# A change to a kernel

A Trainium2 kernel in raw Bass. Each change is traced through the code before it is run; then its result is given, and at the end why.

## The inputs

The reference program's inputs, by name, type and shape:

~~~text
L0_attn_hidden_states: float32 [16, 512, 128]
L0_attn_Wq: float32 [128, 128]
L0_attn_bq: float32 [128]
L0_attn_Wk: float32 [128, 128]
L0_attn_bk: float32 [128]
L0_attn_Wv: float32 [128, 128]
L0_attn_bv: float32 [128]
L0_attn_Wo: float32 [128, 128]
L0_attn_bo: float32 [128]
L0_attn_rel_bias: float32 [32, 16]
L0_ffn_W1: float32 [8, 128, 512]
L0_ffn_b1: float32 [8, 512]
L0_ffn_W2: float32 [8, 512, 128]
L0_ffn_b2: float32 [8, 128]
L0_ffn_Wg: float32 [128, 8]
L0_ffn_bg: float32 [8]
~~~

## The kernel

This version passes the check below. Parts that the changes do not touch are left out, as marked.

~~~python
from contextlib import ExitStack
import numpy as np
import concourse.bass as bass
from concourse import mybir
from concourse.alu_op_type import AluOpType as ALU
F32 = mybir.dt.float32
BF16 = mybir.dt.bfloat16
F16 = mybir.dt.float16
I32 = mybir.dt.int32
U32 = mybir.dt.uint32
ACT = mybir.ActivationFunctionType
AXX = mybir.AxisListType.X
P = 128
S = 512
D = 128
H = 16
HD = D // H
T = S // P
BUCKETS = 32
FAR = 59
HALF = 64
NPARTS = 3
STACK = NPARTS * NPARTS * HD
STEPS = (S // HALF - 1) * NPARTS
ROWS1 = STACK + STEPS
ROWS2 = ROWS1 + NPARTS
UH = 8
BW = 2 * HALF - 6
B1W = P + HALF
# ... lines 30 to 36 left out
LN_STEPS = 4 + 3 * NEWTON
E = 8
# ... lines 39 to 54 stand in the diff
        self.i, self.p, self.b = i, p, 2 * i + p
    def next(self, k):
# ... lines 57 to 60 left out
def layer(nc, ctx, nb, io, out):
    sb = lambda name, shape, dt: ctx.enter_context(nc.sbuf_tensor(name, shape, dt))
    pb = lambda name, shape, dt: ctx.enter_context(nc.psum_tensor(name, shape, dt))
# ... lines 64 to 74 stand in the diff
    wo = sb("wo", [P, D], F32)
    bq = sb("bq", [P, 1], F32)
    bqs = sb("bqs", [P, 1], F32)
    bk = sb("bk", [P, 1], F32)
    bv = sb("bv", [P, D], F32)
    bo = sb("bo", [P, D], F32)
# ... lines 81 to 88 stand in the diff
    pt = [sb(f"pt{n}", [P, 4, T, S], F32) for n in range(2)]
    vp = [sb(f"vp{n}", [P, T, H, 32], F32) for n in range(2)]
# ... lines 91 to 94 left out
    x2 = sb("x2", [P, T, D], F32)
    xn = sb("xn", [P, T, D], F32)
    xnt = [sb(f"xnt{n}", [P, S], F32) for n in range(2)]
    q32 = sb("q32", [P, S], F32)
    k32 = sb("k32", [P, S], F32)
# ... lines 100 to 107 left out
    stats, mv, ln_a, ln_y, ln_t = (
        [sb(f"{name}{n}", shape, F32) for n in range(2)]
        for name, shape in (("stats", [P, T, 6]), ("mv", [P, T, 2]), ("ln_a", [P, T]), ("ln_y", [P, T]), ("ln_t", [P, T])))
# ... lines 111 to 115 left out
    dsel = sb("dsel", [STEPS, H], F32)
    wg = sb("wg", [P, E], F32)
# ... lines 118 to 144 stand in the diff
    tab_off = q32[:, ntiles:2 * ntiles].bitcast(I32)
# ... lines 146 to 152 stand in the diff
    misc = pb("misc", [P, S], F32)
    bias_scr = dram("bias_scr", (P, H, S), F32)
# ... lines 155 to 198 stand in the diff
    bias_ps = sem("bias_ps")
    bias_sb = sem("bias_sb")
# ... lines 201 to 212 left out
    misc_free = sem("misc_free")
# ... lines 214 to 237 left out
    rows_set = sem("rows_set")
# ... lines 239 to 241 left out
    chosen_set = sem("chosen_set")
    slots_set = sem("slots_set")
    dispatched = sem("dispatched")
# ... lines 245 to 248 left out
    brow_in = sem("brow_in")
    dummy_set = sem("dummy_set")
    base_set = sem("base_set")
    w_in = sem("w_in")
    table_chain = sem("table_chain")
    pads_set = sem("pads_set")
    padded = sem("padded")
    tables_set = sem("tables_set")
    xg_in = [sem(f"xg_in{n}") for n in range(DEEP)]
    meta_set = sem("meta_set")
    xgt_full = sem("xgt_full")
    xgt_set = sem("xgt_set")
    h_full = sem("h_full")
# ... lines 262 to 278 stand in the diff
    TAIL = ["gate_a", "rank_a", "out", "rowst", "gate_b", "rank_b"]
# ... lines 280 to 293 left out
        before = len(PROLOGUE) + sum(len(slot_jobs(b)) for b in range(min(seq.b, nb)))
# ... lines 295 to 312 left out
    def unit_buf(seq, h):
        return 2 * seq.p + h // UH
# ... lines 315 to 346 stand in the diff
        pe.wait_ge(bcol_set, 2)
        pe.wait_ge(tables_set, 1)
# ... lines 349 to 389 stand in the diff
            act.wait_ge(xgt_full, n + 1)
            at_least(act, h_full, n - 1, n - 2)
            nc.scalar.copy(xgt[k % 2], xgtp[k % 2]).then_inc(xgt_set, 1)
# ... lines 393 to 405 stand in the diff
                if left > 2:
# ... lines 407 to 514 stand in the diff
                sp.wait_ge(xn_set, seq.b - 1)
            sp.dma_start(xin[seq.p][:], io["x"][bass.ds(seq.b, 1)].rearrange("o (t p) d -> p (o t) d", p=P)).then_inc(x_in[seq.p], 16)
# ... lines 517 to 521 left out
        def load_stack(seq, half):
# ... lines 523 to 527 left out
            for i in range(NPARTS):
                for j in range(NPARTS):
                    r = HD * (NPARTS * i + j)
                    for dst, which, part in ((qst, 0, i), (kst, 1, j)):
                        src = qk_scr[seq.p][which, part].rearrange("(h d) s -> d h s", d=HD)
                        sp.dma_start(dst[buf][r:r + HD], src[:, UH * half:UH * half + UH, :]).then_inc(stack_in[buf], 16)
        def store_ctx(seq, g):
            sp.wait_ge(ctx_copied, 4 * seq.b + g + 1)
            sp.dma_start(ctx_scr[seq.p][g], ctxu[g % 2][:]).then_inc(ctx_out[g % 2], 16)
# ... lines 537 to 543 stand in the diff
                         (wo[:], io["wo"]), (bq[:], io["bq"].rearrange("(p o) -> p o", o=1)),
                         (bk[:], io["bk"].rearrange("(p o) -> p o", o=1)),
# ... lines 546 to 548 left out
            sp.dma_start(dst, src).then_inc(consts_in, 16)
        for buf in range(4):
            sp.dma_start(kst[buf][STACK:ROWS2], io["kstatic"].rearrange("r (o s) -> r o s", o=1).to_broadcast((ROWS2 - STACK, UH, S))).then_inc(static_in, 16)
        sp.wait_ge(bias_sb, H)
        sp.dma_start(bias_scr, bias_rows).then_inc(bias_out, 16)
        for half in range(2):
            sp.wait_ge(steps_set, half + 1)
            for buf in (half, half + 2):
                sp.dma_start(qst[buf][STACK:ROWS1], steprows).then_inc(steps_out, 16)
        sp.wait_ge(bias_out, 16)
# ... lines 559 to 564 stand in the diff
        for half in range(2):
            load_stack(Seq(0, 0), half)
# ... lines 567 to 570 left out
        sp.dma_start(b_scr[:, 0:E * DFF].rearrange("s (p f) -> p s f", p=P), bcols[:, :, 0:nb1]).then_inc(bcol_out, 16)
# ... lines 572 to 629 left out
    def _(pe):
# ... lines 631 to 653 left out
        def job_out(seq, count):
            open_misc(count)
            pe.wait_ge(ctxt_set, seq.b + 1)
            for t in range(T):
                mm = nc.tensor.matmul(misc[:, D * t:D * t + D], ctxt[:, P * t:P * t + P], wo[:], start=True, stop=True)
            mm.then_inc(misc_full, 1)
        def job_rowst(seq, count):
# ... lines 661 to 667 stand in the diff
            for t in range(T):
                mm = nc.tensor.matmul(misc[:, E * t:E * t + E], rowst[:, P * t:P * t + P], wg[:], start=True, stop=True)
            mm.then_inc(misc_full, 1)
        def job_rank(seq, count):
# ... lines 672 to 685 stand in the diff
            if h % UH == 0 and tiles[0] == 0:
                uses = 18 * 16
                pe.wait_ge(stack_in[buf], uses * (seq.i + 1))
# ... lines 689 to 713 left out
        def weigh_values(seq, h):
# ... lines 715 to 720 left out
            for c in range(4):
                mm = nc.tensor.matmul(pvp[32 * c:32 * c + 32, :], vp[seq.p][:, t, 4 * (h // 4) + c, :],
                                      pt[par][:, c, t, :], start=(t == 0), stop=(t == T - 1))
            mm.then_inc(pv_done, 1)
        pe.wait_ge(bias_consts_in, 48)
        banks = [s2p[0][:, 0, :], s2p[0][:, 1, :], s2p[1][:, 0, :], s2p[1][:, 1, :]]
# ... lines 727 to 733 stand in the diff
            k = PROLOGUE.index(f"xt{n}") + 1
# ... lines 735 to 895 left out
        experts_functions(act)
# ... lines 897 to 908 stand in the diff
            link(ins).then_inc(stats_seen, 1)
            for t in range(T):
                ins = nc.vector.bn_aggr(mv[n][:, t, :], stats[n][:, t, :])
# ... lines 912 to 956 left out
        def ln2_apply(seq, half):
# ... lines 958 to 967 stand in the diff
        GATE_STEPS = 10
        def take_top(seq, count):
            link = chain_of(gate_chain, GATE_STEPS * seq.b)
            dve.wait_ge(misc_full, count)
            nc.vector.tensor_tensor(logits[:], misc[:, 0:T * E].rearrange("p (t e) -> p t e", t=T),
                                    bg[:].rearrange("p (o e) -> p o e", o=1).to_broadcast((P, T, E)), ALU.add).then_inc(misc_free, 1)
            dve.wait_ge(misc_free, count).then_inc(logits_seen, 1)
            for t in range(T):
                ins = nc.vector.max(top[:, t, :], logits[:, t, :])
            link(ins)
            nc.vector.tensor_tensor(gate_d[:], top[:, :, 1], top[:, :, 0], ALU.subtract).then_inc(gate_diff, 1)
        def choose(seq):
            link = chain_of(gate_chain, GATE_STEPS * seq.b + 1)
            for t in range(T):
                ins = nc.vector.max_index(topi[:, t, :], top[:, t, :], logits[:, t, :])
            link(ins)
            link(nc.vector.tensor_copy(choice[:], topi[:, :, 0:TOPK]))
            link(nc.vector.tensor_tensor(
# ... lines 986 to 992 stand in the diff
            def step(k, ins):
# ... lines 994 to 1013 stand in the diff
        def add_v_bias(seq, count):
# ... lines 1015 to 1017 left out
            nc.vector.tensor_tensor(vp[seq.p][:, :, :, 0:HD], misc[:].rearrange("p (t h d) -> p t h d", t=T, h=H),
                                    bv[:].rearrange("p (o h d) -> p o h d", o=1, h=H).to_broadcast((P, T, H, HD)),
                                    ALU.add).then_inc(misc_free, 1)
# ... lines 1021 to 1033 left out
        def take_maxima(seq, h, tiles=range(T)):
# ... lines 1035 to 1044 left out
        def add_residual(seq, count):
# ... lines 1046 to 1049 left out
            nc.vector.tensor_tensor(x2[:].rearrange("p t d -> p (t d)"), misc[:], xres[:].rearrange("p t d -> p (t d)"),
                                    ALU.add).then_inc(misc_free, 1)
        chain = [0]
        def link(ins):
            chain[0] += 1
            ins.then_inc(bias_chain, 1)
# ... lines 1056 to 1063 stand in the diff
        delta = bias_rows[0:STEPS, :, 0]
# ... lines 1065 to 1071 left out
        for half in range(2):
            if half:
                dve.wait_ge(steps_out, 32)
            for hh in range(UH):
                h = UH * half + hh
# ... lines 1077 to 1083 stand in the diff
        link(nc.vector.tensor_scalar(band2[:], toep2, 1.0 / BIAS_SCALE, None, ALU.mult))
        link(nc.vector.scalar_tensor_tensor(toep2[HALF:P], toep2[HALF:P], 1.0 / BIAS_SCALE, band2[HALF:P], ALU.mult, ALU.subtract))
        link(nc.vector.tensor_scalar(band1[:], toep1, 1.0 / BIAS_SCALE, None, ALU.mult))
        link(nc.vector.memset(band1[0:HALF, :, P:B1W], 0.0))
        nc.vector.tensor_scalar(band2[HALF:P], toep2[HALF:P], LOW_SCALE, None, ALU.mult).then_inc(band_set, 1)
# ... lines 1089 to 1160 left out
        for half in range(2):
# ... lines 1162 to 1168 left out
    def _(pool):
# ... lines 1170 to 1172 left out
        def split(seq, k, count, src, parts):
# ... lines 1174 to 1179 left out
            pool.tensor_tensor(rest[:], src[:], parts[:, 0, :], ALU.subtract).then_inc(parts_chain, 1)
# ... lines 1181 to 1183 left out
            pool.tensor_tensor(parts[:, 2, :], rest[:], parts[:, 1, :], ALU.subtract).then_inc(qk_parts, 1)
        def add_out_bias(seq):
            pool.wait_ge(xres_in, 16 * (seq.b + 1))
# ... lines 1187 to 1197 stand in the diff
        def split_biases():
            nb1 = E * DFF // P
            pool.wait_ge(bcol_in, 32)
            steps = 0
            for src, lo, hi in ((b1col, 0, nb1), (b2col, nb1, (E * DFF + E * D) // P)):
                r = brest[:, 0:hi - lo]
                for n, (o, i0, i1) in enumerate(((bcols[:, 0, lo:hi], src[:], None), (r, src[:], bcols[:, 0, lo:hi]),
                                                 (bcols[:, 1, lo:hi], r, None), (bcols[:, 2, lo:hi], r, bcols[:, 1, lo:hi]))):
                    ins = pool.tensor_copy(o, i0) if i1 is None else pool.tensor_tensor(o, i0, i1, ALU.subtract)
# ... lines 1207 to 1236 left out
def buckets():
    d = np.arange(S)
    f = np.maximum(d, 1).astype(np.float32) / np.float32(16)
    large = 16 + (np.log(f) / np.float32(np.log(4.0)) * np.float32(16)).astype(np.int32)
    return np.where(d < 16, d, np.minimum(large, BUCKETS - 1))
# ... lines 1242 to 1259 stand in the diff
    assert bucket[FAR] == BUCKETS - 1 and bucket[FAR - 1] < BUCKETS - 1
    onehot = np.zeros((BUCKETS, S), np.float32)
# ... lines 1262 to 1265 left out
    stepmask = np.zeros((STEPS, S + NPARTS), np.float32)
# ... lines 1267 to 1288 left out
def kernel(**inputs):
# ... lines 1290 to 1293 left out
    nb = arrays["x"].shape[0]
# ... lines 1295 to 1301 stand in the diff
~~~

## The check

Each version is built for the chip and then run in the instruction-level simulator with its race detector on. The run must end, and the outputs must be finite and agree with the reference within bounds. A version can fail by a data race, a semaphore race, a deadlock, NaN or inf, wrong values, a read of memory that it has not written, or a refusal by the build. The simulator fills memory that was never written with NaN and refuses most reads of bytes that still belong to an earlier tile.

## Change 1, to the kernel above

~~~diff
--- before.py
+++ after.py
@@ -39,16 +39,16 @@
 TOPK = 2
 DFF = 512
 FT = DFF // P
+TILE = 2 * P
+TJ = TILE // P
 ROW = D + 4
-ID_COL, W_COL, PAD_COL = D, D + 1, D + 3
-R2 = 2 * E
+ID_COL, W_COL = D, D + 1
 C_IDS = 0
 C_IOTA8 = C_IDS + T
 C_SIGN = C_IOTA8 + E
 C_BASE = C_SIGN + E
-C_DUMMY = C_BASE + R2
-C_PADID = C_DUMMY + 1
-C_IOTA = C_PADID + 1
+C_PADID = C_BASE + E
+C_IOTA = C_PADID + TJ
 DEEP = 4
 class Seq:
     def __init__(self, i, p):
@@ -64,11 +64,10 @@
     sem = lambda name: ctx.enter_context(nc.semaphore(name))
     dram = lambda name, shape, dt: nc.dram_tensor(name, shape, dt, kind="Internal").ap()
     tokens = nb * S
-    region = tokens + P
-    tiles = tokens // P + E
-    tiles += -tiles % DEEP
-    ntiles = TOPK * tiles
-    numbers_w = C_IOTA + tiles
+    region = tokens + TILE
+    ntiles = TOPK * tokens // TILE + E - 1
+    ntiles += -ntiles % DEEP
+    numbers_w = C_IOTA + ntiles
     wq = sb("wq", [P, D], F32)
     wk = sb("wk", [P, D], F32)
     wv = sb("wv", [P, D], F32)
@@ -81,8 +80,6 @@
     ident = sb("ident", [P, P], F32)
     pick = sb("pick", [P, 3, P], F16)
     rel = sb("rel", [BUCKETS, H], F32)
-    onehot = sb("onehot", [BUCKETS, S], F32)
-    stepmask = sb("stepmask", [STEPS, S + NPARTS], F32)
     stacks = sb("stacks", [P, 4, 2, UH, S], BF16)
     qst = [stacks[0:ROWS2, n, 0] for n in range(4)]
     kst = [stacks[0:ROWS2, n, 1] for n in range(4)]
@@ -118,27 +115,29 @@
     bg = sb("bg", [P, E], F32)
     numbers = sb("numbers", [P, numbers_w], F32)
     order = sb("order", [P, 2, P], BF16)
-    rows = sb("rows", [P, T, ROW], F32)
+    rows = sb("rows", [P, T, TOPK, ROW], F32)
+    padrows = sb("padrows", [P, TJ, ROW], F32)
     rowst = sb("rowst", [P, S], F32)
     logits = sb("logits", [P, T, E], F32)
     top = sb("top", [P, T, E], F32)
     topi = sb("topi", [P, T, E], U32)
     choice = sb("choice", [P, T, TOPK], F32)
     chosen = sb("chosen", [P, T * TOPK, E], F32)
-    chosenb = sb("chosenb", [P, T * TOPK, E], BF16)
+    picked = sb("picked", [P, T * TOPK, E], F32)
+    chosenb = sb("chosenb", [P, T, E], BF16)
     gate_d = sb("gate_d", [P, T], F32)
     gate_e = sb("gate_e", [P, T], F32)
     gate_s = sb("gate_s", [P, T], F32)
     token_base = sb("token_base", [P, 1], F32)
-    counts = sb("counts", [P, R2], F32)
-    place = sb("place", [P, T, R2], F32)
+    counts = sb("counts", [P, E], F32)
+    place = sb("place", [P, T, E], F32)
     slot_f = sb("slot_f", [P, T * TOPK], F32)
     slot_i = sb("slot_i", [P, T * TOPK], U32)
     b1col = sb("b1col", [P, E * DFF // P], F32)
     b2col = sb("b2col", [P, E * D // P], F32)
     bcols = sb("bcols", [P, NPARTS, (E * DFF + E * D) // P], BF16)
     brest = sb("brest", [P, E * DFF // P], F32)
-    ones3 = sb("ones3", [NPARTS, P], BF16)
+    ones3 = sb("ones3", [NPARTS, TILE], BF16)
     w1 = stacks[:, 0].rearrange("p k h s -> p (k h s)").bitcast(F32)
     w2 = stacks[:, 1].rearrange("p k h s -> p (k h s)").bitcast(F32)
     tab_row = q32[:, 0:ntiles].bitcast(I32)
@@ -146,7 +145,7 @@
     tab_gelu = q32[:, 2 * ntiles:3 * ntiles]
     tab_silu = k32[:, 0:ntiles]
     tab_half = k32[:, ntiles:2 * ntiles]
-    pad_i = k32[:, 2 * ntiles:2 * ntiles + R2 + 1].bitcast(U32)
+    tab_pad = k32[:, 2 * ntiles:2 * ntiles + E].bitcast(I32)
     s1p = [pb(f"s1p{n}", [P, S], F32) for n in range(2)]
     s2p = [pb(f"s2p{n}", [P, 2, S], F32) for n in range(2)]
     pvp = pb("pvp", [P, S], F32)
@@ -155,44 +154,47 @@
     qk_scr = [dram(f"qk_scr{n}", (2, NPARTS, P, S), BF16) for n in range(2)]
     ctx_scr = [dram(f"ctx_scr{n}", (4, P, S), F32) for n in range(2)]
     m_scr = [dram(f"m_scr{n}", (NPARTS, UH * T, P), BF16) for n in range(2)]
-    disp = dram("disp", (R2 * region + P, ROW), F32)
+    disp = dram("disp", (E * region + TILE, ROW), F32)
     b_scr = dram("b_scr", (NPARTS, E * DFF + E * D), BF16)
     rden_scr = [dram(f"rden_scr{n}", (P, S // HD), F32) for n in range(2)]
     flat0 = pt[0][:].rearrange("p a t s -> p (a t s)")
     bias_rows = pt[1][:].rearrange("p a t s -> p (a t) s")
     toep2 = flat0[:, 0:H * BW].rearrange("p (h w) -> p h w", h=H)
-    toep1 = flat0[:, 2048:2048 + H * B1W].rearrange("p (h w) -> p h w", h=H)
-    steprows = flat0[0:STEPS, 5120:5120 + UH * S // 2].bitcast(BF16).rearrange("p (h s) -> p h s", h=UH)
+    at = H * BW
+    toep1 = flat0[:, at:at + H * B1W].rearrange("p (h w) -> p h w", h=H)
+    at += H * B1W
+    steprows = flat0[0:STEPS, at:at + UH * S // 2].bitcast(BF16).rearrange("p (h s) -> p h s", h=UH)
+    at += UH * S // 2
+    stepmask = flat0[0:STEPS, at:at + S + NPARTS]
+    at += S + NPARTS
+    onehot = flat0[0:BUCKETS, at:at + S]
     spare = [pt[n][:].rearrange("p a t s -> p (a t s)") for n in range(2)]
     cut = lambda n, at, width: spare[n][:, at:at + width]
-    few = cut(0, 0, 16 * 64).rearrange("p (r n) -> p r n", r=R2)[:, :, 0:tokens // P]
+    per_expert = tokens // TILE
+    few = cut(0, 0, E * per_expert).rearrange("p (e n) -> p e n", e=E)
     before = cut(0, 1024, ntiles * E).rearrange("p (n e) -> p n e", e=E)
-    weighed = cut(0, 2560, ntiles * E).rearrange("p (n e) -> p n e", e=E)
-    tcount = cut(0, 4096, R2)
-    tsum = cut(0, 4112, R2)
-    cnt = cut(0, 4128, R2)
-    one8 = cut(0, 4144, E)
-    tab_e = cut(0, 4160, ntiles)
-    tab_t = cut(0, 4320, ntiles)
-    tab_r = cut(0, 4480, ntiles)
-    pad_f = cut(0, 4640, R2 + 1)
-    padrow = cut(0, 4672, ROW)
-    xg = [cut(1, ROW * n, ROW) for n in range(DEEP)]
-    xgt = [cut(1, 640 + P * n, P) for n in range(2)]
-    ids = [cut(1, 900 + 4 * n, 1).bitcast(U32) for n in range(DEEP)]
-    wts = [cut(1, 916 + 4 * n, TOPK) for n in range(DEEP)]
-    yw = [cut(1, 1024 + D * n, D) for n in range(DEEP)]
-    gelu = [cut(1, 1536 + DFF * n, DFF) for n in range(2)]
-    tanh = [cut(1, 2560 + DFF * n, DFF) for n in range(2)]
-    silu = [cut(1, 3584 + DFF * n, DFF) for n in range(2)]
-    acts = [cut(1, 4608 + DFF * n, DFF) for n in range(2)]
-    actst = [cut(1, 5632 + DFF * n, DFF) for n in range(2)]
+    weighed = cut(0, 2048, ntiles * E).rearrange("p (n e) -> p n e", e=E)
+    tcount = cut(0, 3072, E)
+    tsum = cut(0, 3088, E)
+    cnt = cut(0, 3104, E)
+    one8 = cut(0, 3120, E)
+    tab_e = cut(0, 3136, ntiles)
+    tab_t = cut(0, 3264, ntiles)
+    tab_r = cut(0, 3392, ntiles)
+    gelu = [cut(1, 4 * TILE * n, 4 * TILE).rearrange("p (f n) -> p f n", f=FT) for n in range(2)]
+    acts = [cut(1, 4 * TILE * (2 + n), 4 * TILE).rearrange("p (f n) -> p f n", f=FT) for n in range(2)]
+    xg = [cut(1, 4096 + TJ * ROW * n, TJ * ROW).rearrange("p (j r) -> p j r", j=TJ) for n in range(DEEP)]
+    xgt = [cut(1, 5248 + TILE * n, TILE) for n in range(2)]
+    w1t = [cut(1, 5760 + DFF * n, DFF) for n in range(2)]
+    yw = [cut(1, 6784 + TJ * D * n, TJ * D).rearrange("p (j d) -> p j d", j=TJ) for n in range(2)]
+    ids = [cut(1, 7296 + 4 * n, TJ).bitcast(U32) for n in range(DEEP)]
+    wts = [cut(1, 7312 + 4 * n, TJ) for n in range(DEEP)]
+    b1t = [cut(1, 7328 + DFF // 2 * n, DFF // 2)[0:NPARTS].bitcast(BF16) for n in range(2)]
     b1rows = vp[0][0:NPARTS].rearrange("s t h c -> s (t h c)").bitcast(BF16)
     b2rows = spare[0][0:NPARTS, 4864:4864 + E * DFF // 2].bitcast(BF16)
-    hp = s1p
-    xgtp = [s2p[0][:, n, 0:P] for n in range(2)]
-    actstp = [s2p[1][:, n, :] for n in range(2)]
-    yp = [pvp[:, 0:D], misc[:, 0:D]]
+    hp = [s2p[n][:].rearrange("p b (f n) -> p (b f) n", n=TILE) for n in range(2)]
+    xgtp = [s1p[n][:, 0:TILE] for n in range(2)]
+    yp = [pvp[:, 0:TJ * D].rearrange("p (j d) -> p j d", j=TJ), misc[:, 0:TJ * D].rearrange("p (j d) -> p j d", j=TJ)]
     bias_consts_in = sem("bias_consts_in")
     consts_in = sem("consts_in")
     ones_set = sem("ones_set")
@@ -262,17 +264,18 @@
     functions_set = sem("functions_set")
     silu_set = sem("silu_set")
     acts_set = sem("acts_set")
-    actst_full = sem("actst_full")
-    actst_set = sem("actst_set")
     y_full = sem("y_full")
     y_set = sem("y_set")
-    y_out = [sem(f"y_out{n}") for n in range(DEEP)]
+    y_out = sem("y_out")
+    w1_in = [sem(f"w1_in{n}") for n in range(2)]
+    rows_doubled = sem("rows_doubled")
     dummy_out = sem("dummy_out")
     dispatch_started = sem("dispatch_started")
     stats_seen = sem("stats_seen")
     logits_seen = sem("logits_seen")
     split_started = sem("split_started")
     add_started = sem("add_started")
+    double_started = sem("double_started")
     LAST = nb - 1
     PROLOGUE = ["xt0", "q0", "k0", "v0", "xt1", "q1", "k1", "m0"]
     SLOT = ["gate", "rank", "m_mid", "v", "xt", "q", "k", "out", "m_end", "rowst"]
@@ -315,32 +318,50 @@
     def unit_no(seq, h):
         return 2 * seq.b + h // UH
     turns = ntiles // DEEP
-    def tile_loop(emit, eng, phases):
-        emit(0, 0)
-        cuts = [1, turns // 2, turns - 1] if phases else [1, turns - 1]
-        for c in range(len(cuts) - 1):
-            with eng.Fori(cuts[c], cuts[c + 1]) as m:
-                emit(m, c)
-        emit(turns - 1, 1)
+    def tile_loop(emit, eng):
+        emit(0)
+        with eng.Fori(1, turns - 1) as m:
+            emit(m)
+        emit(turns - 1)
     def at_least(eng, sem_, value, from_):
         if not isinstance(from_, int) or from_ >= 0:
             eng.wait_ge(sem_, value)
+    by_tile = lambda ap: ap.rearrange("(j p) r -> p j r", p=P)
     def experts_loads(sp):
         sp.wait_ge(pv_done, 4 * T * nb)
         sp.dma_start(b2rows.rearrange("s (e f) -> s e f", e=E)[:, :, 0:D], b_scr[:, E * DFF:].rearrange("s (e d) -> s e d", e=E)).then_inc(brow_in, 16)
+        sp.wait_ge(pads_set, 2)
+        for e in range(E):
+            row = sp.value_load(tab_pad[0:1, e:e + 1], min_val=0, max_val=E * region)
+            sp.dma_start(by_tile(disp[bass.ds(row, TILE)]), padrows[:]).then_inc(padded, 16)
+        sp.wait_ge(brow_in, 32)
+        sp.wait_ge(w_in, 32)
         sp.wait_ge(tables_set, 1)
-        sp.wait_ge(padded, 16 * (R2 + 1))
+        sp.wait_ge(padded, 16 * (E + 1))
         sp.wait_ge(dispatched, 16 * TOPK * T * nb)
-        def turn(m, c):
+        def load_tile(n, k):
+            row = sp.value_load(tab_row[0:1, bass.ds(n, 1)], min_val=0, max_val=E * region)
+            at_least(sp, xgt_full, n - DEEP + 1, n - DEEP)
+            at_least(sp, meta_set, n - DEEP + 1, n - DEEP)
+            sp.dma_start(xg[k], by_tile(disp[bass.ds(row, TILE)])).then_inc(xg_in[k], 16)
+        def load_w1(n, k):
+            off = sp.value_load(tab_off[0:1, bass.ds(n, 1)], min_val=0, max_val=(E - 1) * DFF)
+            at_least(sp, h_full, n - 1, n - 2)
+            sp.dma_start(w1t[k % 2], w1[:, bass.ds(off, DFF)]).then_inc(w1_in[k % 2], 16)
+            sp.dma_start(b1t[k % 2], b1rows[:, bass.ds(off, DFF)]).then_inc(w1_in[k % 2], 16)
+        for n in range(2):
+            load_tile(n, n)
+        for n in range(2):
+            load_w1(n, n)
+        def turn(m):
             for k in range(DEEP):
                 n = DEEP * m + k
-                row = sp.value_load(tab_row[0:1, bass.ds(n, 1)], min_val=0, max_val=R2 * region)
-                at_least(sp, xgt_full, n - DEEP + 1, n - DEEP)
-                at_least(sp, meta_set, n - DEEP + 1, n - DEEP)
-                sp.dma_start(xg[k], disp[bass.ds(row, P)]).then_inc(xg_in[k], 16)
-        tile_loop(turn, sp, False)
-        for k in range(DEEP):
-            sp.wait_ge(y_out[k], 16 * turns)
+                left = ntiles - n if isinstance(n, int) else DEEP
+                if left > 2:
+                    load_tile(n + 2, (k + 2) % DEEP)
+                    load_w1(n + 2, (k + 2) % DEEP)
+        tile_loop(turn, sp)
+        sp.wait_ge(y_out, 32 * ntiles)
     def experts_products(pe):
         pe.wait_ge(w_in, 32)
         pe.wait_ge(brow_in, 32)
@@ -349,41 +370,42 @@
         def transpose_rows(n, k, m):
             pe.wait_ge(xg_in[k], 16 * (m + 1))
             at_least(pe, xgt_set, n - 1, n - 2)
-            nc.tensor.transpose(xgtp[k % 2], xg[k][:, 0:D], ident[:]).then_inc(xgt_full, 1)
-        def hidden(n, k):
-            off = pe.value_load(tab_off[0:1, bass.ds(n, 1)], min_val=0, max_val=(E - 1) * DFF)
+            for j in range(TJ):
+                mm = nc.tensor.transpose(xgtp[k % 2][:, P * j:P * j + P], xg[k][:, j, 0:D], ident[:])
+            mm.then_inc(xgt_full, 1)
+        def hidden(n, k, uses):
+            pe.wait_ge(w1_in[k % 2], 32 * uses)
             pe.wait_ge(xgt_set, n + 1)
             at_least(pe, silu_set, n - 1, n - 2)
-            nc.tensor.matmul(hp[k % 2][:], xgt[k % 2], w1[:, bass.ds(off, DFF)], start=True, stop=False)
-            nc.tensor.matmul(hp[k % 2][:], ones3[:], b1rows[:, bass.ds(off, DFF)], start=False, stop=True).then_inc(h_full, 1)
-        def transpose_acts(n, k):
-            pe.wait_ge(acts_set, n + 1)
-            at_least(pe, actst_set, n - 1, n - 2)
             for f in range(FT):
-                mm = nc.tensor.transpose(actstp[k % 2][:, P * f:P * f + P], acts[k % 2][:, P * f:P * f + P], ident[:])
-            mm.then_inc(actst_full, 1)
+                nc.tensor.matmul(hp[k % 2][:, f, :], w1t[k % 2][:, P * f:P * f + P], xgt[k % 2], start=True, stop=False)
+                mm = nc.tensor.matmul(hp[k % 2][:, f, :], b1t[k % 2][:, P * f:P * f + P], ones3[:], start=False, stop=True)
+            mm.then_inc(h_full, 1)
         def back(n, k):
             off = pe.value_load(tab_off[0:1, bass.ds(n, 1)], min_val=0, max_val=(E - 1) * DFF)
-            pe.wait_ge(actst_set, n + 1)
+            pe.wait_ge(acts_set, n + 1)
             at_least(pe, y_set, n - 1, n - 2)
-            for f in range(FT):
-                nc.tensor.matmul(yp[k % 2], actst[k % 2][:, P * f:P * f + P], w2[:, bass.ds(off + P * f, D)], start=(f == 0), stop=False)
-            nc.tensor.matmul(yp[k % 2], ones3[:], b2rows[:, bass.ds(off, D)], start=False, stop=True).then_inc(y_full, 1)
-        for n in range(3):
+            for j in range(TJ):
+                for f in range(FT):
+                    nc.tensor.matmul(yp[k % 2][:, j, :], acts[k % 2][:, f, P * j:P * j + P], w2[:, bass.ds(off + P * f, D)],
+                                     start=(f == 0), stop=False)
+                mm = nc.tensor.matmul(yp[k % 2][:, j, :], ones3[:, 0:P], b2rows[:, bass.ds(off, D)], start=False, stop=True)
+            mm.then_inc(y_full, 1)
+        for n in range(2):
             transpose_rows(n, n, 0)
         for n in range(2):
-            hidden(n, n)
-        def turn(m, c):
+            hidden(n, n, 1)
+        transpose_rows(2, 2, 0)
+        def turn(m):
             for k in range(DEEP):
                 n = DEEP * m + k
                 left = ntiles - n if isinstance(n, int) else DEEP
-                transpose_acts(n, k)
                 if left > 2:
-                    hidden(n + 2, (k + 2) % DEEP)
+                    hidden(n + 2, (k + 2) % DEEP, (DEEP // 2) * m + (k + 2) // 2 + 1)
                 back(n, k)
                 if left > 3:
                     transpose_rows(n + 3, (k + 3) % DEEP, m + (k + 3) // DEEP)
-        tile_loop(turn, pe, False)
+        tile_loop(turn, pe)
     def experts_functions(act):
         act.wait_ge(tables_set, 1)
         def copy_rows(n, k):
@@ -393,13 +415,15 @@
         def functions(n, k):
             act.wait_ge(h_full, n + 1)
             at_least(act, acts_set, n - 1, n - 2)
-            nc.scalar.activation(gelu[k % 2], hp[k % 2][:], ACT.Gelu, scale=tab_gelu[:, bass.ds(n, 1)])
-            nc.scalar.activation(tanh[k % 2], hp[k % 2][:], ACT.Tanh, scale=tab_half[:, bass.ds(n, 1)]).then_inc(functions_set, 1)
-        for n in range(3):
+            nc.scalar.activation(gelu[k % 2], hp[k % 2], ACT.Gelu, scale=tab_gelu[:, bass.ds(n, 1)])
+            at_least(act, y_full, n - 1, n - 2)
+            nc.scalar.activation(acts[k % 2], hp[k % 2], ACT.Tanh, scale=tab_half[:, bass.ds(n, 1)]).then_inc(functions_set, 1)
+        for n in range(2):
             copy_rows(n, n)
         for n in range(2):
             functions(n, n)
-        def turn(m, c):
+        copy_rows(2, 2)
+        def turn(m):
             for k in range(DEEP):
                 n = DEEP * m + k
                 left = ntiles - n if isinstance(n, int) else DEEP
@@ -407,108 +431,88 @@
                     functions(n + 2, (k + 2) % DEEP)
                 if left > 3:
                     copy_rows(n + 3, (k + 3) % DEEP)
-        tile_loop(turn, act, False)
-    def experts_vectors(dve):
+        tile_loop(turn, act)
+    def chain_on(eng, sem_, before):
         done = [0]
         def link(ins):
             done[0] += 1
-            ins.then_inc(table_chain, 1)
-            dve.wait_ge(table_chain, done[0])
-        link(nc.vector.tensor_tensor(cnt, counts[:], numbers[:, C_BASE:C_BASE + R2], ALU.subtract))
-        link(nc.vector.tensor_scalar(pad_f[:, 0:R2], counts[:], numbers[:, C_PADID:C_PADID + 1], -float(tokens), ALU.add, ALU.add))
-        link(nc.vector.tensor_copy(pad_f[:, R2:], numbers[:, C_DUMMY:C_DUMMY + 1]))
-        link(nc.vector.tensor_copy(pad_i, pad_f))
-        link(nc.vector.memset(padrow, 0.0))
-        nc.vector.memset(padrow[:, PAD_COL:PAD_COL + 1], 1.0)
-        nc.vector.tensor_copy(padrow[:, ID_COL:ID_COL + 1], numbers[:, C_PADID:C_PADID + 1]).then_inc(pads_set, 1)
-        link(nc.vector.tensor_scalar(cnt, cnt, 1.0 / P, None, ALU.mult))
-        wide = (P, R2, tokens // P)
-        link(nc.vector.tensor_tensor(few, numbers[:, C_IOTA:C_IOTA + tokens // P].rearrange("p (o n) -> p o n", o=1).to_broadcast(wide),
-                                     cnt.rearrange("p (r o) -> p r o", o=1).to_broadcast(wide), ALU.is_lt))
+            ins.then_inc(sem_, 1)
+            return eng.wait_ge(sem_, before + done[0])
+        return link
+    def experts_vectors(dve):
+        link = chain_on(dve, table_chain, 0)
+        link(nc.vector.tensor_copy(tab_pad, counts[:])).then_inc(pads_set, 1)
+        link(nc.vector.tensor_tensor(cnt, counts[:], numbers[:, C_BASE:C_BASE + E], ALU.subtract))
+        link(nc.vector.tensor_scalar(cnt, cnt, 1.0 / TILE, None, ALU.mult))
+        wide = (P, E, per_expert)
+        link(nc.vector.tensor_tensor(few, numbers[:, C_IOTA:C_IOTA + per_expert].rearrange("p (o n) -> p o n", o=1).to_broadcast(wide),
+                                     cnt.rearrange("p (e o) -> p e o", o=1).to_broadcast(wide), ALU.is_lt))
         link(nc.vector.tensor_reduce(tcount, few, AXX, ALU.add))
         link(nc.vector.memset(one8, 1.0))
-        for c in range(TOPK):
-            link(nc.vector.tensor_tensor_scan(tsum[:, E * c:E * c + E], one8, tcount[:, E * c:E * c + E], 0.0, ALU.mult, ALU.add))
-        wide = (P, tiles, E)
-        for c in range(TOPK):
-            mine = slice(tiles * c, tiles * c + tiles)
-            per_e = lambda ap: ap.rearrange("p (o e) -> p o e", o=1).to_broadcast(wide)
-            link(nc.vector.tensor_tensor(before[:, mine, :], per_e(tsum[:, E * c:E * c + E]),
-                                         numbers[:, C_IOTA:C_IOTA + tiles].rearrange("p (n o) -> p n o", o=1).to_broadcast(wide), ALU.is_le))
-            link(nc.vector.tensor_tensor(weighed[:, mine, :], before[:, mine, :], per_e(tcount[:, E * c:E * c + E]), ALU.mult))
-            link(nc.vector.tensor_reduce(tab_t[:, mine], weighed[:, mine, 0:E - 1], AXX, ALU.add))
-            link(nc.vector.tensor_tensor(tab_t[:, mine], numbers[:, C_IOTA:C_IOTA + tiles], tab_t[:, mine], ALU.subtract))
-            link(nc.vector.tensor_scalar(tab_t[:, mine], tab_t[:, mine], float(P), float(E * c * region), ALU.mult, ALU.add))
-            link(nc.vector.tensor_tensor(weighed[:, mine, :], before[:, mine, :], per_e(numbers[:, C_SIGN:C_SIGN + E]), ALU.mult))
+        link(nc.vector.tensor_tensor_scan(tsum, one8, tcount, 0.0, ALU.mult, ALU.add))
+        wide = (P, ntiles, E)
+        iota = numbers[:, C_IOTA:C_IOTA + ntiles]
+        per_e = lambda ap: ap.rearrange("p (o e) -> p o e", o=1).to_broadcast(wide)
+        link(nc.vector.tensor_tensor(before, per_e(tsum), iota.rearrange("p (n o) -> p n o", o=1).to_broadcast(wide), ALU.is_le))
+        link(nc.vector.tensor_tensor(weighed, before, per_e(tcount), ALU.mult))
+        link(nc.vector.tensor_reduce(tab_t, weighed[:, :, 0:E - 1], AXX, ALU.add))
+        link(nc.vector.tensor_tensor(tab_t, iota, tab_t, ALU.subtract))
+        link(nc.vector.tensor_scalar(tab_t, tab_t, float(TILE), None, ALU.mult))
+        link(nc.vector.tensor_tensor(weighed, before, per_e(numbers[:, C_SIGN:C_SIGN + E]), ALU.mult))
         link(nc.vector.tensor_reduce(tab_e, before[:, :, 0:E - 1], AXX, ALU.add))
-        link(nc.vector.tensor_scalar(tab_r, tab_e, float(DFF), None, ALU.mult))
-        link(nc.vector.tensor_copy(tab_off, tab_r))
+        link(nc.vector.tensor_scalar(tab_off, tab_e, float(DFF), None, ALU.mult))
         link(nc.vector.tensor_reduce(tab_silu, weighed[:, :, 0:E - 1], AXX, ALU.add))
         link(nc.vector.tensor_scalar(tab_gelu, tab_silu, -1.0, 1.0, ALU.mult, ALU.add))
         link(nc.vector.tensor_scalar(tab_half, tab_silu, 0.5, None, ALU.mult))
         link(nc.vector.scalar_tensor_tensor(tab_r, tab_e, float(region), tab_t, ALU.mult, ALU.add))
-        link(nc.vector.tensor_scalar(tab_t, tab_r, -1.0, float(R2 * region), ALU.mult, ALU.add))
+        link(nc.vector.tensor_scalar(tab_t, tab_r, -1.0, float(E * region), ALU.mult, ALU.add))
         link(nc.vector.tensor_tensor(tab_t, tab_t, before[:, :, E - 1], ALU.mult))
-        link(nc.vector.tensor_tensor(tab_r, tab_r, tab_t, ALU.add))
-        nc.vector.tensor_copy(tab_row, tab_r).then_inc(tables_set, 1)
+        nc.vector.tensor_tensor(tab_row, tab_r, tab_t, ALU.add).then_inc(tables_set, 1)
         def take_numbers(n, k, m):
             dve.wait_ge(xg_in[k], 16 * (m + 1))
-            at_least(dve, y_out[k], 16 * m, m - 1)
-            nc.vector.scalar_tensor_tensor(ids[k], xg[k][:, PAD_COL:PAD_COL + 1], float(P * k), xg[k][:, ID_COL:ID_COL + 1], ALU.mult, ALU.add)
-            nc.vector.tensor_copy(wts[k], xg[k][:, W_COL:W_COL + TOPK]).then_inc(meta_set, 1)
+            at_least(dve, y_out, 32 * (n - DEEP + 1), n - DEEP)
+            nc.vector.tensor_copy(ids[k], xg[k][:, :, ID_COL])
+            nc.vector.tensor_copy(wts[k], xg[k][:, :, W_COL]).then_inc(meta_set, 1)
         def activations(n, k):
             dve.wait_ge(functions_set, n + 1)
-            nc.vector.scalar_tensor_tensor(silu[k % 2], tanh[k % 2], tab_silu[:, bass.ds(n, 1)], hp[k % 2][:], ALU.add, ALU.mult).then_inc(silu_set, 1)
+            nc.vector.scalar_tensor_tensor(acts[k % 2], acts[k % 2], tab_silu[:, bass.ds(n, 1)], hp[k % 2], ALU.add, ALU.mult).then_inc(silu_set, 1)
             dve.wait_ge(silu_set, n + 1)
-            at_least(dve, actst_full, n - 1, n - 2)
-            nc.vector.scalar_tensor_tensor(acts[k % 2], silu[k % 2], 0.5, gelu[k % 2], ALU.mult, ALU.add).then_inc(acts_set, 1)
-        def copy_acts(n, k):
-            dve.wait_ge(actst_full, n + 1)
-            at_least(dve, y_full, n - 1, n - 2)
-            nc.vector.tensor_copy(actst[k % 2], actstp[k % 2]).then_inc(actst_set, 1)
-        def weigh(n, k, c):
+            nc.vector.scalar_tensor_tensor(acts[k % 2], acts[k % 2], 0.5, gelu[k % 2], ALU.mult, ALU.add).then_inc(acts_set, 1)
+        def weigh(n, k):
             dve.wait_ge(y_full, n + 1)
-            nc.vector.tensor_scalar(yw[k], yp[k % 2], wts[k][:, c:c + 1], None, ALU.mult).then_inc(y_set, 1)
+            at_least(dve, y_out, 32 * (n - 1), n - 2)
+            for j in range(TJ):
+                ins = nc.vector.tensor_scalar(yw[k % 2][:, j, :], yp[k % 2][:, j, :], wts[k][:, j:j + 1], None, ALU.mult)
+            ins.then_inc(y_set, 1)
         dve.wait_ge(tables_set, 1)
-        for n in range(3):
+        for n in range(2):
             take_numbers(n, n, 0)
         activations(0, 0)
-        def turn(m, c):
+        def turn(m):
             for k in range(DEEP):
                 n = DEEP * m + k
                 left = ntiles - n if isinstance(n, int) else DEEP
-                copy_acts(n, k)
                 if left > 1:
                     activations(n + 1, (k + 1) % DEEP)
-                weigh(n, k, c)
-                if left > 3:
-                    take_numbers(n + 3, (k + 3) % DEEP, m + (k + 3) // DEEP)
-        tile_loop(turn, dve, True)
+                weigh(n, k)
+                if left > 2:
+                    take_numbers(n + 2, (k + 2) % DEEP, m + (k + 2) // DEEP)
+        tile_loop(turn, dve)
     def experts_scatters(pool):
-        pool.wait_ge(pads_set, 1)
-        for r in range(R2 + 1):
-            pool.indirect_dma_start(disp, bass.IndirectOffsetOnAxis(pad_i[:, r:r + 1], 0), padrow, None).then_inc(padded, 16)
         pool.wait_ge(x2_out, 16 * nb)
         pool.wait_ge(dummy_out, 16)
-        def turn(m, c):
-            if isinstance(m, int) and m == turns - 1:
-                c = 1
+        def turn(m):
             for k in range(DEEP):
-                pool.wait_ge(y_set, DEEP * m + k + 1).then_inc(add_started, 1)
-                pool.indirect_dma_start(out, bass.IndirectOffsetOnAxis(ids[k], 0), yw[k], None, compute_op=ALU.add).then_inc(y_out[k], 16)
-        half = turns // 2
-        turn(0, 0)
-        with pool.Fori(1, half) as m:
-            turn(m, 0)
-        for k in range(DEEP):
-            pool.wait_ge(y_out[k], 16 * half)
-        with pool.Fori(half, turns - 1) as m:
-            turn(m, 1)
-        turn(turns - 1, 1)
+                n = DEEP * m + k
+                at_least(pool, y_out, 32 * n, n - 1)
+                pool.wait_ge(y_set, n + 1).then_inc(add_started, 1)
+                for j in range(TJ):
+                    pool.indirect_dma_start(out, bass.IndirectOffsetOnAxis(ids[k][:, j:j + 1], 0), yw[k % 2][:, j, :], None, compute_op=ALU.add).then_inc(y_out, 16)
+        tile_loop(turn, pool)
     block = ctx.enter_context(nc.Block())
     @block.sync
     def _(sp):
-        for dst, src in ((rel[:], io["rel"]), (onehot[:], io["onehot"]), (stepmask[:], io["stepmask"])):
+        for dst, src in ((rel[:], io["rel"]), (onehot, io["onehot"]), (stepmask, io["stepmask"])):
             sp.dma_start(dst, src).then_inc(bias_consts_in, 16)
         def load_x(seq):
             if not (seq.known and seq.b < 2):
@@ -537,7 +541,7 @@
         load_x(Seq(0, 0))
         load_x(Seq(0, 1))
         sp.wait_ge(dummy_set, 1)
-        sp.dma_start(out[tokens:].rearrange("(k p) d -> p k d", p=P), xn[:, 0:DEEP, :]).then_inc(dummy_out, 16)
+        sp.dma_start(by_tile(out[tokens:]), padrows[:, :, 0:D]).then_inc(dummy_out, 16)
         for dst, src in ((ident[:], io["ident"]), (wg[:], io["wg"]), (numbers[:], io["numbers"]), (order[:], io["order"]),
                          (bg[:], io["bg"].rearrange("(o e) -> o e", o=1).to_broadcast((P, E))),
                          (wq[:], io["wq"]), (wk[:], io["wk"]), (wv[:], io["wv"]),
@@ -559,6 +563,8 @@
         for lo in (0, HALF):
             sp.dma_start(toep2[lo:lo + HALF], bass.AP(bias_scr.tensor, HALF - 1, [[H * S - 1, HALF], [S, H], [1, BW]])).then_inc(toep_in, 16)
         sp.dma_start(toep1, bass.AP(bias_scr.tensor, FWD + P - 1, [[H * S - 1, P], [S, H], [1, B1W]])).then_inc(toep_in, 16)
+        sp.wait_ge(pads_set, 1)
+        sp.dma_start(by_tile(disp[E * region:]), padrows[:]).then_inc(padded, 16)
         sp.dma_start(b1col[:], io["b1"].rearrange("e (a f) -> (e a) f", a=P // E)).then_inc(bcol_in, 16)
         sp.dma_start(b2col[:], io["b2"].rearrange("e (a d) -> (e a) d", a=P // E)).then_inc(bcol_in, 16)
         store_parts(Seq(0, 0))
@@ -661,7 +667,7 @@
             open_misc(count)
             pe.wait_ge(rows_set, seq.b + 1)
             for t in range(T):
-                mm = nc.tensor.transpose(misc[:, P * t:P * t + P], rows[:, t, 0:D], ident[:])
+                mm = nc.tensor.transpose(misc[:, P * t:P * t + P], rows[:, t, 0, 0:D], ident[:])
             mm.then_inc(misc_full, 1)
         def job_gate(seq, count):
             open_misc(count)
@@ -672,14 +678,11 @@
             open_misc(count)
             pe.wait_ge(chosen_set, seq.b + 1)
             for t in range(T + 1):
-                dst = misc[:, R2 * t:R2 * t + R2]
-                whole = range(t)
-                for u in whole:
-                    mm = nc.tensor.matmul(dst, order[:, 1, :], chosenb[:, TOPK * u:TOPK * u + TOPK, :],
-                                          start=(u == 0), stop=(t == T and u == T - 1))
+                dst = misc[:, E * t:E * t + E]
+                for u in range(t):
+                    mm = nc.tensor.matmul(dst, order[:, 1, :], chosenb[:, u, :], start=(u == 0), stop=(t == T and u == T - 1))
                 if t < T:
-                    mm = nc.tensor.matmul(dst, order[:, 0, :], chosenb[:, TOPK * t:TOPK * t + TOPK, :],
-                                          start=(t == 0), stop=True)
+                    mm = nc.tensor.matmul(dst, order[:, 0, :], chosenb[:, t, :], start=(t == 0), stop=True)
             mm.then_inc(misc_full, 1)
         def max_scores(seq, h, tiles):
             buf, hh = unit_buf(seq, h), h % UH
@@ -727,7 +730,7 @@
         for h in range(H):
             if h >= 4:
                 pe.wait_ge(bias_sb, h - 3)
-            nc.tensor.matmul(banks[h % 4], rel[:, h:h + 1].to_broadcast((BUCKETS, P)), onehot[:], start=True, stop=True).then_inc(bias_ps, 1)
+            nc.tensor.matmul(banks[h % 4], rel[:, h:h + 1].to_broadcast((BUCKETS, P)), onehot, start=True, stop=True).then_inc(bias_ps, 1)
         pe.wait_ge(consts_in, 14 * 16)
         for n in range(2):
             s = Seq(0, n)
@@ -897,12 +900,7 @@
     @block.vector
     def _(dve):
         def chain_of(sem_, before):
-            done = [0]
-            def link(ins):
-                done[0] += 1
-                ins.then_inc(sem_, 1)
-                return dve.wait_ge(sem_, before + done[0])
-            return link
+            return chain_on(dve, sem_, before)
         def measure(n, src, link):
             for t in range(T):
                 ins = nc.vector.bn_stats(stats[n][:, t, :], src[:, t, :])
@@ -958,10 +956,11 @@
             if half == 0 and not (seq.known and seq.b == 0):
                 dve.wait_ge(dispatched, 16 * TOPK * T * seq.b)
             for t in (2 * half, 2 * half + 1):
-                nc.vector.tensor_scalar(rows[:, t, 0:D], x2[:, t, :], mv[1][:, t, 0:1], ln_y[1][:, t:t + 1],
+                nc.vector.tensor_scalar(rows[:, t, 0, 0:D], x2[:, t, :], mv[1][:, t, 0:1], ln_y[1][:, t:t + 1],
                                         ALU.subtract, ALU.mult)
             if half:
-                nc.vector.tensor_scalar(rows[:, :, ID_COL], numbers[:, C_IDS:C_IDS + T], token_base[:], None, ALU.add).then_inc(rows_set, 1)
+                nc.vector.tensor_scalar(rows[:, :, :, ID_COL], numbers[:, C_IDS:C_IDS + T].rearrange("p (t o) -> p t o", o=1).to_broadcast((P, T, TOPK)),
+                                        token_base[:], None, ALU.add).then_inc(rows_set, 1)
                 dve.wait_ge(rows_set, seq.b + 1)
                 nc.vector.tensor_scalar(token_base[:], token_base[:], float(S), None, ALU.add).then_inc(base_set, 1)
                 dve.wait_ge(base_set, seq.b + 1)
@@ -986,7 +985,8 @@
                 chosen[:], choice[:].rearrange("p t (c o) -> p (t c) o", o=1).to_broadcast((P, T * TOPK, E)),
                 numbers[:, C_IOTA8:C_IOTA8 + E].rearrange("p (o e) -> p o e", o=1).to_broadcast((P, T * TOPK, E)),
                 ALU.is_equal))
-            nc.vector.tensor_copy(chosenb[:], chosen[:]).then_inc(chosen_set, 1)
+            both = chosen[:].rearrange("p (t c) e -> p t c e", c=TOPK)
+            nc.vector.tensor_tensor(chosenb[:], both[:, :, 0, :], both[:, :, 1, :], ALU.add).then_inc(chosen_set, 1)
         def weigh_choices(seq):
             dve.wait_ge(gate_exp, seq.b + 1)
             n = GATE_STEPS * seq.b + 4
@@ -994,20 +994,20 @@
                 ins.then_inc(gate_chain, 1)
                 dve.wait_ge(gate_chain, n + k)
             step(1, nc.vector.tensor_scalar(gate_s[:], gate_e[:], 1.0, None, ALU.add))
-            step(2, nc.vector.reciprocal(rows[:, :, W_COL], gate_s[:]))
-            step(3, nc.vector.tensor_tensor(rows[:, :, W_COL + 1], rows[:, :, W_COL], gate_e[:], ALU.mult))
+            step(2, nc.vector.reciprocal(rows[:, :, 0, W_COL], gate_s[:]))
+            step(3, nc.vector.tensor_tensor(rows[:, :, 1, W_COL], rows[:, :, 0, W_COL], gate_e[:], ALU.mult))
         def place_rows(seq, count):
             n = GATE_STEPS * seq.b + 7
             def step(k, ins):
                 ins.then_inc(gate_chain, 1)
                 dve.wait_ge(gate_chain, n + k)
-            over_t = lambda ap: ap.rearrange("p (o r) -> p o r", o=1).to_broadcast((P, T, R2))
             dve.wait_ge(misc_full, count)
-            step(1, nc.vector.tensor_tensor(place[:], misc[:, 0:T * R2].rearrange("p (t r) -> p t r", t=T), over_t(counts[:]), ALU.add))
-            nc.vector.tensor_tensor(counts[:], counts[:], misc[:, T * R2:(T + 1) * R2], ALU.add).then_inc(misc_free, 1)
-            step(2, nc.vector.tensor_tensor(place[:].rearrange("p t (c e) -> p (t c) e", e=E), place[:].rearrange("p t (c e) -> p (t c) e", e=E),
-                                            chosen[:], ALU.mult))
-            step(3, nc.vector.tensor_reduce(slot_f[:], place[:].rearrange("p t (c e) -> p (t c) e", e=E), AXX, ALU.add))
+            step(1, nc.vector.tensor_tensor(place[:], misc[:, 0:T * E].rearrange("p (t e) -> p t e", t=T),
+                                            counts[:].rearrange("p (o e) -> p o e", o=1).to_broadcast((P, T, E)), ALU.add))
+            nc.vector.tensor_tensor(counts[:], counts[:], misc[:, T * E:(T + 1) * E], ALU.add).then_inc(misc_free, 1)
+            step(2, nc.vector.tensor_tensor(picked[:].rearrange("p (t c) e -> p t c e", c=TOPK), chosen[:].rearrange("p (t c) e -> p t c e", c=TOPK),
+                                            place[:].rearrange("p t (o e) -> p t o e", o=1).to_broadcast((P, T, TOPK, E)), ALU.mult))
+            step(3, nc.vector.tensor_reduce(slot_f[:], picked[:], AXX, ALU.add))
             if not (seq.known and seq.b == 0):
                 dve.wait_ge(dispatched, 16 * TOPK * T * seq.b)
             nc.vector.tensor_copy(slot_i[:], slot_f[:]).then_inc(slots_set, 1)
@@ -1056,8 +1056,7 @@
             dve.wait_ge(bias_chain, chain[0])
         nc.vector.memset(token_base[:], 0.0)
         nc.vector.memset(rows[:], 0.0)
-        nc.vector.memset(xn[:, 0:DEEP, :], 0.0).then_inc(dummy_set, 1)
-        dve.wait_ge(dummy_out, 16)
+        nc.vector.memset(padrows[:], 0.0).then_inc(dummy_set, 1)
         layernorm_rows(Seq(0, 0))
         dve.wait_ge(bias_sb, H)
         dve.wait_ge(bias_consts_in, 48)
@@ -1077,7 +1076,9 @@
                 ins = nc.vector.tensor_scalar(steprows[:, hh, :], stepmask[:, 0:S], dsel[:, h:h + 1], None, ALU.mult)
             ins.then_inc(steps_set, 1)
         dve.wait_ge(consts_in, 14 * 16)
-        nc.vector.tensor_copy(counts[:], numbers[:, C_BASE:C_BASE + R2])
+        nc.vector.tensor_copy(counts[:], numbers[:, C_BASE:C_BASE + E])
+        dve.wait_ge(dummy_out, 16)
+        nc.vector.tensor_copy(padrows[:, :, ID_COL], numbers[:, C_PADID:C_PADID + TJ]).then_inc(pads_set, 1)
         add_v_bias(Seq(0, 0), PROLOGUE.index("v0") + 1)
         layernorm_rows(Seq(0, 1))
         dve.wait_ge(toep_in, 48)
@@ -1187,11 +1188,14 @@
             pool.tensor_tensor(xres[:], xres[:], bo[:].rearrange("p (o d) -> p o d", o=1).to_broadcast((P, T, D)),
                                ALU.add).then_inc(xres_set, 1)
         def dispatch(seq):
+            pool.wait_ge(rows_set, seq.b + 1).then_inc(double_started, 1)
+            pool.tensor_copy(rows[:, :, 1, 0:D], rows[:, :, 0, 0:D]).then_inc(rows_doubled, 1)
+            pool.wait_ge(rows_doubled, seq.b + 1)
             pool.wait_ge(slots_set, seq.b + 1).then_inc(dispatch_started, 1)
             for t in range(T):
                 for c in range(TOPK):
                     k = TOPK * t + c
-                    pool.indirect_dma_start(disp, bass.IndirectOffsetOnAxis(slot_i[:, k:k + 1], 0), rows[:, t, :], None).then_inc(dispatched, 16)
+                    pool.indirect_dma_start(disp, bass.IndirectOffsetOnAxis(slot_i[:, k:k + 1], 0), rows[:, t, c, :], None).then_inc(dispatched, 16)
         def normalise(seq):
             pool.wait_ge(norm_in, 32 * (seq.b + 1))
             pool.tensor_tensor(ctxt[:], ctxt[:], rdenb[:], ALU.mult).then_inc(ctxt_set, 1)
@@ -1242,18 +1246,17 @@
 def constants(nb):
     bf16 = mybir.dt.np(BF16)
     tokens = nb * S
-    region = tokens + P
-    tiles = tokens // P + E
-    tiles += -tiles % DEEP
-    numbers = np.zeros((P, C_IOTA + tiles), np.float32)
+    region = tokens + TILE
+    ntiles = TOPK * tokens // TILE + E - 1
+    ntiles += -ntiles % DEEP
+    numbers = np.zeros((P, C_IOTA + ntiles), np.float32)
     lane = np.arange(P)
     numbers[:, C_IDS:C_IOTA8] = lane[:, None] + P * np.arange(T)
     numbers[:, C_IOTA8:C_SIGN] = np.arange(E)
     numbers[:, C_SIGN:C_BASE] = 1 - 2 * (np.arange(E) % 2)
-    numbers[:, C_BASE:C_DUMMY] = region * np.arange(R2)
-    numbers[:, C_DUMMY] = R2 * region + lane
-    numbers[:, C_PADID] = tokens + lane
-    numbers[:, C_IOTA:] = np.arange(tiles)
+    numbers[:, C_BASE:C_PADID] = region * np.arange(E)
+    numbers[:, C_PADID:C_IOTA] = tokens + lane[:, None] + P * np.arange(TJ)
+    numbers[:, C_IOTA:] = np.arange(ntiles)
     order = np.ones((P, 2, P), np.float32)
     order[:, 0, :] = lane[:, None] < lane[None, :]
     bucket = buckets()
@@ -1295,7 +1298,7 @@
     arrays.update(constants(nb))
     io = {name: nc.dram_tensor(f"in_{name}", a.shape, mybir.dt.from_np(a.dtype), kind="ExternalInput").ap()
           for name, a in arrays.items()}
-    out = nc.dram_tensor("out_rows", (nb * S + DEEP * P, D), F32, kind="ExternalOutput").ap()
+    out = nc.dram_tensor("out_rows", (nb * S + TILE, D), F32, kind="ExternalOutput").ap()
     build(nc, nb, io, out)
     r = run_bass_kernel_spmd(nc, [{f"in_{name}": a for name, a in arrays.items()}], core_ids=[0])
     return r.results[0]["out_rows"][0:nb * S].reshape(nb, S, D)
~~~

### Trace

**Step 1. Hunks in order.**
- Constants: `TILE=256`, `TJ=2`; `R2`, `PAD_COL`, `C_DUMMY` gone; `C_BASE` 8 wide, `C_PADID` 2 wide; new `ntiles`, `region`.
- SBUF: `onehot`, `stepmask` become views of `flat0` (`pt[0]`); `rows` gains a choice axis; `padrows`, `picked` new; `ones3` 256 wide; `tab_pad` in `k32`.
- `spare` views re-cut; `hp` on `s2p`, `xgtp` on `s1p`, `yp` two halves of `pvp`/`misc`.
- Semaphores: `y_out` single, `w1_in` pair, `rows_doubled`, `double_started`; `actst_*` gone.
- SP: pad writes, tile and w1 prefetch. PE: transposed hidden product. ACT: Tanh into `acts`. DVE: one table, in-place activations. Pool: scatters serialised per tile.
- Prologue: `padrows` memset, dummy store, ID column. Ranking: one group of 8. Dispatch: `rows` doubled by Pool. Constants and `out` resized.

**Step 2. `flat0` layout.** BW=122, so `toep2` is 0..1952; B1W=192 gives `toep1` 1952..5024; `steprows` 2048 more, 7072; `stepmask` 515, 7587; `onehot` 512, 8099. `pt[0]` holds 4*4*512=8192, so no overlap. The loads raise `bias_consts_in`; PE and DVE both wait for 48 before reading. DVE's `stepmask` reads precede `band_set` on its queue. The line ordering the first softmax write of `pt[0]` is left out; `steprows` and the bands already lived in that buffer.

**Step 3. `spare[1]` layout.** `gelu` 0..2048, `acts` 2048..4096, `xg` 4096..5152 (264 each), `xgt` 5248..5760, `w1t` ..6784, `yw` ..7296, `ids` ..7310, `wts` 7312..7326, `b1t` 7328..7840. Disjoint. In `spare[0]` with 16 sequences, ntiles=64+7→72: `before` 1024..1600, `weighed` 2048..2624, tables end by 3520, below `b2rows` at 4864. SBUF: about +3.7 KiB of new tiles against 4.1 KiB removed, so no growth.

**Step 4. Prologue deadlock?** SP issues the dummy store after `dummy_set`, and later stops at `sp.wait_ge(pads_set, 1)`. DVE reaches the ID-column copy after `bias_sb`, `steps_out` 32, `consts_in` and `dummy_out`, all of which SP issued or awaited earlier. There is no cycle. The dummy DMA reads columns 0:128, and column 128 is written after `dve.wait_ge(dummy_out, 16)`.

**Step 5. Ranking.** `chosenb` is the sum of two distinct one-hots, 0 or 1. For t=0 one matmul start and stop; t=1 starts with `order[:,1]` u=0, then `order[:,0]` start False; t=4 sums four. Columns 8t..8t+8 in one bank, each group closed before the next start. The Trainium skill's PSUM page says `first_mm` clears bits over the bank, not data, so finished columns stay. `picked` is `chosen` times the broadcast `place`, reduced to `slot_f` index 2t+c, which dispatch uses. `GATE_STEPS` still counts 10.

**Step 6. Doubling rows.** Pool waits `rows_set` b+1, copies, waits `rows_doubled`, then `slots_set`. Can it overwrite rows an earlier scatter still reads? DVE's `rows_set` b+1 comes after `dve.wait_ge(dispatched, 16 * TOPK * T * seq.b)`, so no. Both ID columns and both W columns are written by DVE before `slots_set`. The other columns are zeroed by the memset.

**Step 7. Tables and pads.** Tiles needed are at most 2*tokens/256+7 because eight ceilings add under eight; `ntiles` covers it. For a dummy tile, `tab_t` becomes E*region−tab_r, so the row is E*region, written in the prologue. Pad e starts at counts[e], at most e*region+tokens, and ends inside its region. Tiles reach at most counts+255. `pads_set` 2 comes from `link(...)`, whose returned wait proves the copy complete. `padded` totals 16*9. Do pads meet the last dispatch's scatters, still in flight? Slots are below counts[e], pads at or above, so the addresses are disjoint. Nothing orders them, so only a whole-tensor treatment of indirect scatters would object.

**Step 8. SP loads.** `load_tile(n)` waits `xgt_full` and `meta_set` n−3, freeing slot n−4. `load_w1(n)` waits `h_full` n−1, freeing `w1t` of n−2. Two DMAs share `w1_in`, and the PE waits the full 32*uses: n=2 gives 2, n=4m+k+2 gives 2m+(k+2)//2+1. No later load can fill that count early. `w1` and `b1rows` are read after `w_in` 32 and `brow_in` 32; the issuers of some of those are left out.

**Step 9. PE, ACT, DVE cycle.** Prologue: transposes 0,1; copies 0,1; hidden 0,1; functions 0 and 1; transpose 2. Turn 0: hidden(2) wants `xgt_set` 3 and `silu_set` 1; both come from earlier work. ACT functions(2) waits `y_full` 1 before Tanh into `acts[0]`; back(0) sits after hidden(2) on PE and needs only `acts_set` 1. General turn n: hidden(n+2) needs copy_rows(n+2) from ACT turn n−1, which needs PE turn n−1. SP's `load_tile(n+3)` follows `load_w1(n+2)`, gated by hidden(n), done two turns before. Last turn: `left` 2 or less stops hidden and loads. No cycle.

**Step 10. PSUM and operands.** `hp` f=0,1 share bank 0 of `s2p[n]`, f=2,3 bank 1; each output is 256 fp32 and each pair of matmuls closes before the next start. hidden(n+2) waits `silu_set` n+1, after both ACT reads. `yp` halves are sequential groups, freed by `y_set` n−1. `hp` is the only PSUM input of the DVE instruction. In-place `acts` is elementwise; the second pass waits `silu_set`. Shapes: w1t [128,128] against xgt [128,256]; b1t [3,128] against ones3 [3,256]; acts [128,128] against w2 [128,128].

**Step 11. Scatters.** Pool tile n waits `y_out` 32*n, so only one tile's two DMAs are in flight. The DMA page warns of accumulates to the same bytes; an expert's tile has distinct tokens and pad ids are tokens+p+128j, distinct. DVE `weigh(n)` waits 32*(n−1), which no later tile can fill since tile n−1 starts only after it. `ids[k]` for n waits 32*(n−3). `wts` is read after an own-engine `silu_set` wait that follows its write.

**Step 12. Build concerns.** Int32 outputs of `tensor_scalar` and `tensor_tensor` are converted from fp32 integers that are exact. SP now holds more `value_load` calls (8 pads, 4 prologue, 8+8+4 in turns); whether registers run short is not settled by the printed code.

**Step 13. Weighing.** No fault is established. The riskiest new access is the reuse of `acts`, written by Tanh and read by `back`, closed by `at_least(act, y_full, n - 1, n - 2)`. Residual doubts are the unordered but disjoint pad writes and SP's registers. The forecast is a pass.

Verdict before the run: it passes the check (chance of passing: 77 in 100).

### Result

The version passed the check.

## Why change 1 passed

A near version was refused by the build:

~~~text
AssertionError: ran out of SBUF while allocating tensor logits (dt.float32[128, 4, 8]); need 128B, have 64B (base=229280, top=229344)
  line 1298, in kernel: build(nc, nb, io, out)
  line 1287, in build: layer(nc, ctx, nb, io, out)
  line 123, in layer: logits = sb("logits", [P, T, E], F32)
  line 62, in <lambda>: sb = lambda name, shape, dt: ctx.enter_context(nc.sbuf_tensor(name, shape, dt))
~~~

From that version to this one:

~~~diff
--- before.py
+++ after.py
@@ -81,6 +81,4 @@
     pick = sb("pick", [P, 3, P], F16)
     rel = sb("rel", [BUCKETS, H], F32)
-    onehot = sb("onehot", [BUCKETS, S], F32)
-    stepmask = sb("stepmask", [STEPS, S + NPARTS], F32)
     stacks = sb("stacks", [P, 4, 2, UH, S], BF16)
     qst = [stacks[0:ROWS2, n, 0] for n in range(4)]
@@ -163,6 +161,12 @@
     bias_rows = pt[1][:].rearrange("p a t s -> p (a t) s")
     toep2 = flat0[:, 0:H * BW].rearrange("p (h w) -> p h w", h=H)
-    toep1 = flat0[:, 2048:2048 + H * B1W].rearrange("p (h w) -> p h w", h=H)
-    steprows = flat0[0:STEPS, 5120:5120 + UH * S // 2].bitcast(BF16).rearrange("p (h s) -> p h s", h=UH)
+    at = H * BW
+    toep1 = flat0[:, at:at + H * B1W].rearrange("p (h w) -> p h w", h=H)
+    at += H * B1W
+    steprows = flat0[0:STEPS, at:at + UH * S // 2].bitcast(BF16).rearrange("p (h s) -> p h s", h=UH)
+    at += UH * S // 2
+    stepmask = flat0[0:STEPS, at:at + S + NPARTS]
+    at += S + NPARTS
+    onehot = flat0[0:BUCKETS, at:at + S]
     spare = [pt[n][:].rearrange("p a t s -> p (a t s)") for n in range(2)]
     cut = lambda n, at, width: spare[n][:, at:at + width]
@@ -509,5 +513,5 @@
     @block.sync
     def _(sp):
-        for dst, src in ((rel[:], io["rel"]), (onehot[:], io["onehot"]), (stepmask[:], io["stepmask"])):
+        for dst, src in ((rel[:], io["rel"]), (onehot, io["onehot"]), (stepmask, io["stepmask"])):
             sp.dma_start(dst, src).then_inc(bias_consts_in, 16)
         def load_x(seq):
@@ -727,5 +731,5 @@
             if h >= 4:
                 pe.wait_ge(bias_sb, h - 3)
-            nc.tensor.matmul(banks[h % 4], rel[:, h:h + 1].to_broadcast((BUCKETS, P)), onehot[:], start=True, stop=True).then_inc(bias_ps, 1)
+            nc.tensor.matmul(banks[h % 4], rel[:, h:h + 1].to_broadcast((BUCKETS, P)), onehot, start=True, stop=True).then_inc(bias_ps, 1)
         pe.wait_ge(consts_in, 14 * 16)
         for n in range(2):
~~~

SBUF space was the tightest point: the message shows 229344 as the top. The rule comes from the message: every `sb` tensor must fit below it.

The change adds 2112 B per partition for `rows`, 1056 for `padrows`, 256 for `picked` and 256 for `ones3`. `chosenb`, `counts`, `place` and `numbers` give back 64, 32, 128 and 32, so the net growth is 3424 B. With `onehot` (2048 B) and `stepmask` (2060 B) still separate, the near version stopped at `logits`: "need 128B, have 64B". Removing those two frees 4108 B, 684 more than the growth.

They now live in `flat0`, which holds 8192 floats. Left at the old offsets, `steprows` ended at 7168, and 515 + 512 more would reach 8195, three too many. Packing with `at` from `H * BW` = 1952 gives 5024, 7072, 7587 and 8099, so all five views fit and are disjoint.

The sharing is ordered as far as the printed lines show. PE and DVE wait for `bias_consts_in` 48 before reading. SP waits for `bias_sb` H and both `steps_set` counts before it issues the `toep_in` loads, so DVE's later wait for 48 on `toep_in` follows the `stepmask` reads. The line that orders the first softmax write of `pt[0]` is left out.

On a chip. No chip run of this version is shown, and a pass in the simulator leaves that open.

The trace in hindsight. Steps 2 and 3 decided it: the `flat0` ends 1952, 5024, 7072, 7587 and 8099 recount correctly, and the space balance has the right sign. Step 3's figures are false: "about +3.7 KiB of new tiles against 4.1 KiB removed"; the additions are 3680 B (3.6 KiB), 3424 B net, against 4108 B (4.0 KiB). "No growth" still holds. The other counts recompute.

The pass settles step 12's register doubt for the build, and shows that the checker accepted step 7's pad writes beside the dispatch. Step 2 left the softmax write of `pt[0]` to unseen lines, step 8 some issuers of `w_in` and `brow_in`; step 3 assumed 16 sequences.

To carry over. When a change enlarges SBUF tiles in a nearly full kernel and moves others into a shared buffer, add up bytes gained and freed, then recompute every view's end against the host buffer: here the old offsets would have overrun by three floats.
